# A change to a kernel

A Trainium2 kernel in raw Bass. Each change is traced through the code before it is run; then its result is given, and at the end why.

## The inputs

From the reference program:

~~~python
kernel_name = 'mk_early_fusion_embed_d1_tok_img768_r4_3b362c'
~~~

The reference program's inputs, by name, type and shape:

~~~text
x: float32 [8, 3, 128, 128]
x_txt: int32 [8, 128]
itok_BS_0_4999: int32 [8, 128]
mask_BS_i0_1: int32 [8, 128]
pos_BS: int32 [8, 128]
L0_tok_patch_w: float32 [192, 3, 16, 16]
L0_tok_patch_b: float32 [192]
L0_tok_ln_g: float32 [192]
L0_tok_ln_b: float32 [192]
L0_tok_qkv_w: float32 [192, 576]
L0_tok_qkv_b: float32 [576]
L0_tok_proj_w: float32 [192, 192]
L0_tok_proj_b: float32 [192]
L0_tok_ff1_w: float32 [192, 768]
L0_tok_ff1_b: float32 [768]
L0_tok_ff2_w: float32 [768, 192]
L0_tok_ff2_b: float32 [192]
L0_txt_word_table: float32 [30522, 192]
L0_txt_domain_table: float32 [1250, 128]
L0_txt_pos_table: float32 [128, 192]
L0_txt_type_table: float32 [2, 192]
L0_txt_proj_w: float32 [192, 128]
L0_txt_proj_b: float32 [192]
L0_txt_ln_gamma: float32 [192]
L0_txt_ln_beta: float32 [192]
L0_attn_ln1_g: float32 [192]
L0_attn_ln1_b: float32 [192]
L0_attn_attn_qkv_w: float32 [192, 576]
L0_attn_attn_qkv_b: float32 [576]
L0_attn_attn_proj_w: float32 [192, 192]
L0_attn_attn_proj_b: float32 [192]
L0_attn_ssm_qkv_w: float32 [192, 576]
L0_attn_ssm_qkv_b: float32 [576]
L0_attn_ssm_out_w: float32 [192, 192]
L0_attn_ssm_out_b: float32 [192]
L0_attn_ssm_ln_g: float32 [192]
L0_attn_ssm_ln_b: float32 [192]
L0_attn_out_w: float32 [192, 192]
L0_attn_out_b: float32 [192]
L0_attn_mlp_w1: float32 [192, 768]
L0_attn_mlp_b1: float32 [768]
L0_attn_mlp_w2: float32 [768, 192]
L0_attn_mlp_b2: float32 [192]
L0_attn_lnm_g: float32 [192]
L0_attn_lnm_b: float32 [192]
L0_ffn_gate_w: float32 [16, 192]
L0_ffn_shared_wg: float32 [2, 192, 768]
L0_ffn_shared_wu: float32 [2, 192, 768]
L0_ffn_shared_wd: float32 [2, 768, 192]
L0_ffn_wg: float32 [16, 192, 768]
L0_ffn_wu: float32 [16, 192, 768]
L0_ffn_wd: float32 [16, 768, 192]
~~~

## The kernel

This version passes the check below. Parts that the changes do not touch are left out, as marked.

~~~python
import numpy as np
import concourse.bass as bass
from concourse import mybir
from contextlib import ExitStack
F32 = mybir.dt.float32
I32 = mybir.dt.int32
U32 = mybir.dt.uint32
ALU = mybir.AluOpType
ACT = mybir.ActivationFunctionType
AX = mybir.AxisListType
B = 8
IMG = 64
TXT = 128
L = IMG + TXT
D = 192
KC = 2
DC = D // KC
FF = 768
FM = FF // 128
NH, DH = 12, 16
HG = NH // 4
NI = B * IMG
IT = NI // 128
PAIRS = B // 2
PT = 2 * L
TP = PT // 128
NT = PAIRS * TP
NTOK = B * L
QC = L // 2
E_R, E_S = 16, 2
NE = E_R + E_S
TOPK = 2
RT = (TOPK * NTOK + E_R * 127) // 128
NEG = -10000.0
WINDOW = 64
# ... lines 36 to 41 stand in the diff
                  ("tok_k_b", HG), ("tok_proj_b", KC), ("ln1_g", KC), ("ln1_b", KC), ("q_b", HG), ("k_b", HG),
                  ("q2_b", HG), ("k2_b", HG), ("attn_proj_b", KC), ("ssm_ln_g", KC), ("ssm_ln_b", KC),
                  ("lnm_g", KC), ("lnm_b", KC), ("mlp_b1", FM)]:
# ... lines 45 to 54 left out
def build(nc, a, out):
    ctx = ExitStack()
    with ctx:
        def sb(name, shape, dt=F32):
            return ctx.enter_context(nc.sbuf_tensor(name, shape, dt))
        def sem(name):
            return ctx.enter_context(nc.semaphore(name))
        ident = sb("ident", [128, 128])
        ones = sb("ones", [1, 512])
# ... lines 64 to 68 left out
        w_qk = sb("w_qk", [DC, 4, KC, HG * 128])
        w_v = sb("w_v", [DC, KC, 2 * D])
# ... lines 71 to 76 left out
        w_m1 = sb("w_m1", [DC, KC, FF])
        w_m2 = sb("w_m2", [128, FM, D])
        w_gate = sb("w_gate", [DC, KC, E_R])
        minus_half = sb("minus_half", [128, 4])
        phi_b = sb("phi_b", [128, 2 * HG])
# ... lines 82 to 90 stand in the diff
        ones_sq = sb("ones_sq", [128, 128])
# ... lines 92 to 97 stand in the diff
        PS = ctx.enter_context(nc.psum_tensor("PS", [128, 8, 512], F32))
        ld_const = sem("ld_const")
        ld_patch = sem("ld_patch")
        ld_tok = sem("ld_tok")
        ld_txt = sem("ld_txt")
        ld_attn = sem("ld_attn")
        ld_moe = sem("ld_moe")
        ld_idx = sem("ld_idx")
        gathered = [sem(f"gathered{b}") for b in range(B)]
        set_up = sem("set_up")
        vs = sem("dve_step")
        stored = sem("stored")
# ... lines 110 to 116 stand in the diff
            d_m d_cnt d_slot zeroed scattered
            e_up e_sg e_gu e_dn e_acc
            r_w0 r_w1 r_d0 r_d1 r_x0 r_x1 r_xT r_xe r_g r_sg r_u r_h r_y r_ye r_st0 r_st1 fetched0 fetched1 fetched2 final""".split()
        S = {n: sem(n) for n in names}
# ... lines 121 to 135 left out
        zA = tb("zA", [128, IT, D])
# ... lines 137 to 149 left out
        words = tb("words", [128, B, D])
# ... lines 151 to 160 left out
        x3 = sb("x3", [128, NT, D])
        w_sgu = sb("w_sgu", [DC, E_S, 2, KC, FF])
        w_sdn = sb("w_sdn", [128, E_S, FM, D])
# ... lines 164 to 176 stand in the diff
        nm = tb2("nm", [QC, 2, 2])
        pb = tb2("pb", [QC, 2, SQ + 1])
        pts = tb2("pts", [QC + 1, 2, 3 * QC])
        lin = tb2("lin", [QC, 2, L + QC])
        aoT = tb2("aoT", [128, 2, HG, PT])
        slT = tb2("slT", [DC, KC, PT])
# ... lines 183 to 189 stand in the diff
        def tb3(name, shape, dt=F32):
            return scr3.enter_context(nc.sbuf_tensor(name, shape, dt))
        lg = tb3("lg", [128, NT, E_R])
        r1 = tb3("r1", [128, 4, NT])
        mask = tb3("mask", [128, NT, E_R])
        before = tb3("before", [128, NT, E_R])
        count = tb3("count", [128, E_R])
# ... lines 197 to 208 left out
        w_rgu = tb3("w_rgu", [DC, 2, 2, KC, FF])
# ... lines 210 to 219 left out
        def col(name, i=0, n=128):
            return cols[0:n, COLS[name] + i:COLS[name] + i + 1]
        def row(name, n=D):
            return rows[0:1, ROWS[name]:ROWS[name] + n]
# ... lines 224 to 241 left out
        def _(sp):
# ... lines 243 to 248 left out
            for dst, name in ((pe_tab, "pe_tab"), (w_tff1, "w_tff1"), (w_tff2, "w_tff2"), (w_tq, "w_tq"),
                              (w_tk, "w_tk"), (w_tv, "w_tv"), (w_tproj, "w_tproj")):
                sp.dma_start(dst[:, :, :], a[name]).then_inc(ld_tok, 16)
            sp.dma_start(w_qk[:, :, :, :], a["w_qk"]).then_inc(ld_attn, 16)
            for dst, name in ((rank, "rank"), (w_v, "w_v"), (w_aproj, "w_aproj"), (w_sout, "w_sout"),
                              (w_out, "w_out"), (w_m1, "w_m1"), (w_m2, "w_m2"), (w_gate, "w_gate")):
                sp.dma_start(dst[:, :, :], a[name]).then_inc(ld_attn, 16)
            sp.dma_start(causal[:, :], a["causal"]).then_inc(ld_attn, 16)
            for dst, name in ((keep, "keep"), (pick_sum, "pick_sum"), (head_rows, "head_rows")):
                sp.dma_start(dst[:, :], a[name]).then_inc(ld_attn, 16)
            for dst, name in ((earlier, "earlier"), (steps, "steps"), (tile_no, "tile_no")):
                sp.dma_start(dst[:, :], a[name]).then_inc(ld_moe, 16)
# ... lines 261 to 268 stand in the diff
                sp.dma_start(w_sdn[:, e, :, :], a["shared_wd"][e]).then_inc(ld_moe, 16)
            sp.wait_ge(S["d_slot"], 1)
            sp.wait_ge(S["scattered"], 16 * TOPK * NT)
            def load(i, n, j):
                static = isinstance(i, int)
                if not static or i >= 2:
                    sp.wait_ge(S["r_u"], i - 1)
                at = slice(i, i + 1) if static else bass.ds(i, 1)
                e = sp.value_load(expert[0:1, at], min_val=0, max_val=E_R - 1)
                for k, name in enumerate(("wg", "wu")):
                    sp.dma_start(w_rgu[:, j, k, :, :], a[name][bass.ds(e, 1)].rearrange("o p c n -> p (o c) n")).then_inc(S[f"r_w{j}"], 16)
# ... lines 280 to 283 left out
            for s in range(3):
                sp.wait_ge(S["final"], 4 * (s + 1))
                for t in range(4 * s, 4 * s + 4):
                    p, t = divmod(t, TP)
                    if t == 0:
                        for k in range(2):
                            sp.dma_start(out[2 * p + k, 0:IMG, :], acc[IMG * k:IMG * k + IMG, TP * p, :]).then_inc(stored, 16)
                    else:
                        sp.dma_start(out[2 * p + t - 1, IMG:L, :], acc[:, TP * p + t, :]).then_inc(stored, 16)
            sp.wait_ge(stored, 16 * 2 * B)
        @block.gpsimd
        def _(pool):
            pool.memset(ones[:, :], 1.0).then_inc(set_up, 1)
            pool.memset(minus_half[:, :], -0.5).then_inc(set_up, 1)
# ... lines 298 to 304 stand in the diff
            for b in range(B):
                for j, (dst, table) in enumerate(((words, "word_table"), (types, "type_table"), (poss, "pos_table"),
                                                  (dom, "domain_table"))):
                    pool.indirect_dma_start(dst[:, b, :], None, a[table],
                                            bass.IndirectOffsetOnAxis(ap=ids[:, j, b:b + 1].bitcast(U32), axis=0)
                                            ).then_inc(gathered[b], 16)
                if b == 3:
                    for i in range(IT):
                        pool.wait_ge(S["a_ve"], i + 1)
                        pool.tensor_tensor(rs[:, i:i + 1], ve[:, i:i + 1], minus_half[:, 0:1], ALU.pow).then_inc(S["a_rs"], 1)
            for b in range(B):
                pool.wait_ge(gathered[b], 64)
                pool.tensor_tensor(types[:, b, :], types[:, b, :], poss[:, b, :], ALU.add).then_inc(S["t_tp"], 1)
            pool.wait_ge(ld_txt, 48)
            def text_gain(b):
                pool.wait_ge(S["t_z"], b + 1)
                pool.tensor_tensor(zT_[:, b % 2, :], zT_[:, b % 2, :], gam_txt[:, :], ALU.mult).then_inc(S["t_g"], 1)
                pool.wait_ge(S["t_g"], b + 1)
                pool.tensor_tensor(h_sb[:, IT + b, :], zT_[:, b % 2, :], bet_txt[:, :], ALU.add).then_inc(S["h_txt"], 1)
            for b in range(B):
                pool.wait_ge(S["t_ve"], b + 1)
                pool.tensor_tensor(rsT[:, b:b + 1], veT[:, b:b + 1], minus_half[:, 0:1], ALU.pow).then_inc(S["t_rs"], 1)
# ... lines 327 to 363 stand in the diff
                    bb, g = divmod(n, HG)
                    pool.wait_ge(S["b_rc"], it * (8 * HG) + (4 * n + 4))
                    o, d = (x[:, n % 2, :].rearrange("p (y s) -> p y s", y=2) for x in (o_raw, o_rec))
                    pool.tensor_tensor(aoT[:, :, g, IMG * bb:IMG * bb + IMG], o[:, :, 0:IMG], d[:, :, 0:IMG], ALU.mult)
                    pool.tensor_tensor(aoT[:, :, g, 128 + TXT * bb:128 + TXT * bb + TXT], o[:, :, IMG:L], d[:, :, IMG:L],
                                       ALU.mult).then_inc(S["b_ao"], 1)
                for u in range(2 * NH):
                    bb, h = divmod(u, NH)
                    if u >= 2:
                        pool.wait_ge(S["b_att"], it * (2 * NH) + (u - 1))
                    pool.tensor_tensor(qx[:, u % 2, :, :], qk[:, 0:3:2, h // 4, L * bb:L * bb + L],
                                       head_rows[:, h % 4:h % 4 + 1].rearrange("p (a b) -> p a b", a=1).broadcast_to([128, 2, L]),
                                       ALU.mult).then_inc(S["b_qx"], 1)
                    if u >= 12 and u % 4 == 0:
                        scale_group(u // 4 - 3)
                for n in range(2 * HG - 3, 2 * HG):
# ... lines 380 to 391 stand in the diff
                for k in range(TOPK):
                    pool.indirect_dma_start(x_slots, bass.IndirectOffsetOnAxis(ap=slot[:, k, t:t + 1].bitcast(U32), axis=0),
                                            x3[:, t, :], None).then_inc(S["scattered"], 16)
            def store(i, n, j):
                pool.wait_ge(S["r_ye"], i + 3)
                at = slice(i, i + 1) if isinstance(i, int) else bass.ds(i, 1)
                pool.dma_start(y_tiles[at].rearrange("o p d -> p o d"), ys[:, j:j + 1, :]).then_inc(S[f"r_st{j}"], 16)
# ... lines 399 to 407 left out
        def _(act):
            act.wait_ge(ld_const, 48)
            act.wait_ge(S["a_zT"], IT)
            for c in range(KC):
                act.activation(xT[:, c, :], PS[0:DC, 4 + c, :], ACT.Identity, bias=col("tok_ln_b", c, DC),
                               scale=col("tok_ln_g", c, DC)).then_inc(S["a_xg"], 1)
# ... lines 414 to 418 left out
            def gelu_tanh(base):
                for m in range(FM):
                    bank = m % 4 if base == 0 else 2 + m % 4
# ... lines 422 to 441 left out
            for i in range(IT):
                act.wait_ge(S["a_sub"], i + 1)
                act.activation(pA[:, i % 2, :, :], pA[:, i % 2, :, :], ACT.Exp).then_inc(S["a_exp"], 1)
# ... lines 445 to 447 left out
                act.activation(ptA[:, :, :].rearrange("p h q -> p (h q)"),
                               PS[0:IMG, 4:7, :].rearrange("p a b -> p (a b)"), ACT.Copy).then_inc(S["a_ptc"], 1)
# ... lines 450 to 484 stand in the diff
                        act.wait_ge(S["b_o"], it * (2 * NH) + (u - 1))
                    act.activation(pts[:, u % 2, :], PS[0:QC + 1, 3, 0:3 * QC], ACT.Copy).then_inc(S["b_ptc"], 1)
                def group_out(n):
# ... lines 488 to 490 left out
                    act.activation(o_raw[:, n % 2, :], PS[:, 5 + n % HG, 0:2 * L], ACT.Copy).then_inc(S["b_oc"], 1)
# ... lines 492 to 504 left out
                def gain(done, ready, dst, g_name, b_name, bank):
                    act.wait_ge(S[ready], it * TP + TP)
                    for c in range(KC):
# ... lines 508 to 519 stand in the diff
            def shared(e):
                with act.Fori(0, 3) as s:
# ... lines 522 to 553 left out
        def _(dve):
# ... lines 555 to 557 left out
            def link(ins, alone=False):
                links[0] += 1
                ins.then_inc(vs, 1)
                dve.wait_ge(vs, links[1] + links[0])
                if alone:
                    carry()
# ... lines 564 to 568 left out
            dve.tensor_scalar(phi_b[:, :], cols[:, COLS["q2_b"]:COLS["q2_b"] + 2 * HG], 1e-4, None, ALU.add)
# ... lines 570 to 607 left out
            def less_maximum(i):
                dve.wait_ge(S["a_s"], i + 1)
                sc = PS[:, 0:4, 0:HG * IMG].rearrange("p r (g k) -> p r g k", k=IMG)
                link(dve.reduce_max(mxA[:, :].rearrange("p (r g) -> p r g", r=4), sc, AX.X))
                if i >= 2:
                    dve.wait_ge(S["a_pT"], i - 1)
# ... lines 614 to 624 stand in the diff
                    dve.wait_ge(S["a_on"], i)
                link(dve.reciprocal(rcA[:, :].rearrange("p (h o) -> p h o", o=1), o[:, :, DH:DH + 1]))
                dve.tensor_tensor(oA[:, i, :, :], o[:, :, 0:DH],
                                  rcA[:, :].rearrange("p (h o) -> p h o", o=1).broadcast_to([128, NH, DH]), ALU.mult
                                  ).then_inc(S["a_on"], 1)
            for c in range(KC):
                dve.wait_ge(S["a_pj"], c + 1)
                dve.scalar_tensor_tensor(y1T[:, c, :], PS[0:DC, c, :], col("tok_proj_b", c, DC), xT[:, c, :],
                                         ALU.add, ALU.add).then_inc(S["a_x1"], 1)
            def norm(src, dst, v, r, done, n, arrive=None):
                for t in range(TP):
                    if arrive is not None:
                        link(arrive(t), True)
                    ins = dve.bn_stats(st[:, t, :], src(t))
                link(ins, True)
                for t in range(TP):
                    ins = dve.bn_aggr(mv[:, t, :], st[:, t, :])
                link(ins)
                dve.tensor_scalar(ve[:, 0:TP], mv[:, 0:TP, 1], 1e-5, None, ALU.add).then_inc(S[v], 1)
                dve.wait_ge(S[r], n + 1)
# ... lines 645 to 670 stand in the diff
                        dve.wait_ge(S["b_dn"], it * (2 * HG) + (n + 1))
                        if n >= 2:
                            dve.wait_ge(S["b_ao"], it * (2 * HG) + (n - 1))
                    at = slice(QC * quarter, QC * quarter + QC)
                    dve.reciprocal(o_rec[:, n % 2, at], PS[:, 4, at]).then_inc(S["b_rc"], 1)
                for u in range(2 * NH):
                    dve.wait_ge(S["b_s"], it * (2 * NH) + (u + 1))
# ... lines 678 to 693 left out
                dve.wait_ge(S["c_so"], it * TP + TP)
                dve.wait_ge(S["c_x3c"], it + 1)
                norm(lambda t: PS[:, t, 0:D], lambda t: z[:, t, :], "c_ve1", "c_rs1", "c_z1", it)
                for c in range(KC):
                    dve.wait_ge(S["c_pj"], it * KC + (c + 1))
# ... lines 699 to 715 stand in the diff
            dve.wait_ge(S["c_lg"], 1)
            def over(v):
                return v.rearrange("p (t o) -> p t o", o=1).broadcast_to([128, NT, E_R])
            logits = PS[:, 2, 0:NT * E_R].rearrange("p (t e) -> p t e", e=E_R)
            link(dve.reduce_max(r1[:, 0, :], logits, AX.X))
            dve.tensor_tensor(lg[:, :, :], logits, over(r1[:, 0, :]), ALU.subtract).then_inc(S["c_ls"], 1)
# ... lines 722 to 725 left out
            for k in range(TOPK):
                top, first, hot = r1[:, 2 + k, :], r1[:, 0, :], chosen[:, k, :, :]
# ... lines 728 to 745 left out
            for t in range(NT):
                dst = before[:, t + 1, :] if t + 1 < NT else count[:, :]
# ... lines 748 to 782 left out
            def routed_sum(s):
                dve.wait_ge(S[f"fetched{s}"], 16 * TOPK * 4)
                dve.wait_ge(S["e_acc"], 4 + NT + 4 * (s + 1))
                for t in range(4 * s, 4 * s + 4):
                    for k in range(TOPK):
                        ins = dve.scalar_tensor_tensor(acc[:, t, :], yg[k][:, t, :], weight[:, k, t:t + 1], acc[:, t, :],
# ... lines 789 to 803 left out
        def _(pe):
            def accumulate(dst, pairs):
                for k, (lhs, rhs) in enumerate(pairs):
                    mm = pe.matmul(dst, lhs, rhs, start=(k == 0), stop=(k == len(pairs) - 1))
                return mm
# ... lines 809 to 814 left out
            for i in range(IT):
                pe.wait_ge(S["a_z"], i + 1)
                for c in range(KC):
                    mm = pe.transpose(PS[0:DC, 4 + c, 128 * i:128 * i + 128], zA[:, i, DC * c:DC * c + DC], ident[:, :])
# ... lines 819 to 864 left out
            def img_scores(i):
                if i >= 1:
                    pe.wait_ge(S["a_sub"], i)
                for w in range(2):
                    at = 128 * i + IMG * w
                    for r in range(4):
                        for g in range(HG):
                            mm = pe.matmul(PS[IMG * w:IMG * w + IMG, r, IMG * g:IMG * g + IMG],
# ... lines 873 to 875 left out
            def img_turn_outputs(i):
                pe.wait_ge(S["a_on"], i + 1)
                for c in range(KC):
                    mm = pe.transpose(PS[0:DC, 7, 256 + 128 * c:384 + 128 * c],
# ... lines 880 to 885 left out
            for i in range(IT):
# ... lines 887 to 891 left out
                for k in range(NH):
                    mm = pe.transpose(PS[0:IMG, 4 + k // 4, 128 * (k % 4):128 * (k % 4) + 128], pA[:, i % 2, k, :],
# ... lines 894 to 899 left out
                for w in range(2):
                    for k in range(NH):
                        h = 4 * (k % HG) + k // HG
                        mm = pe.matmul(PS[IMG * w:IMG * w + IMG, 7, (DH + 1) * h:(DH + 1) * (h + 1)],
                                       ptA[:, k, IMG * w:IMG * w + IMG], tv[:, 2 * i + w, h, :], start=True, stop=True)
                mm.then_inc(S["a_o"], 1)
            img_turn_outputs(IT - 1)
            pe.wait_ge(S["a_at"], IT)
            for c in range(KC):
# ... lines 909 to 915 stand in the diff
                    pe.wait_ge(S["h_img"], i - 1)
                at = slice(128 * i, 128 * i + 128)
                dst = PS[:, 6 + i % 2, :]
                for k, (lhs, rhs) in enumerate([(h1T[:, m, at], w_tff2[:, m, :]) for m in range(FM)]
                                               + [(ones[:, 0:128], row("tok_ff2_b"))]):
                    pe.matmul(dst[:, 0:D], lhs, rhs, start=(k == 0), stop=False)
# ... lines 922 to 929 stand in the diff
                        pe.wait_ge(S[ready], it * TP + (t + 1))
# ... lines 931 to 965 stand in the diff
                    pe.wait_ge(S["b_qx"], it * (2 * NH) + (u + 1))
                    if u >= 2:
                        pe.wait_ge(S["b_cp"], it * (2 * NH) + (u - 1))
                    for q, at, k, n in ((1, 0, QC, QC), (1, QC, 0, QC + 1), (0, Q0, 0, QC)):
                        mm = pe.matmul(PS[0:QC, u % 2, at:at + n], qx[:, u % 2, 0, QC * q:QC * q + QC],
                                       qk[:, 1, g, seq + k:seq + k + n], start=True, stop=True)
                    mm.then_inc(S["b_s"], 1)
                    if u >= 1:
                        pe.wait_ge(S["b_lin"], it * (2 * NH) + u)
                    for k in range(2):
                        mm = pe.matmul(PS[0:QC, 2, L * k:L * k + L - QC * k], qk[:, 3, g, seq + QC * k:seq + QC * k + QC],
                                       qx[:, u % 2, 1, QC * k:L], start=True, stop=True)
                    mm.then_inc(S["b_att"], 1)
                def turn(u):
# ... lines 980 to 982 left out
                    for at, src in ((0, Q0), (QC, QC), (2 * QC, 0)):
                        mm = pe.transpose(PS[0:QC + 1, 3, at:at + QC], pb[:, u % 2, src:src + QC + 1], ident[0:QC, 0:QC])
                    mm.then_inc(S["b_pT"], 1)
                def values(u):
                    bb, h = divmod(u, NH)
# ... lines 988 to 995 left out
                    for k in range(2):
                        mm = pe.matmul(o[:, L + QC * k:2 * L], va[0:QC, 2 * bb + k, 1, h, :], lin[:, u % 2, L * k:L * k + L - QC * k],
# ... lines 998 to 1017 left out
                tiles = [slice(128 * t, 128 * t + 128) for t in range(TP)]
                pe.wait_ge(S["b_ao"], it * (2 * HG) + 2 * HG)
                for t in range(TP):
                    accumulate(PS[:, t, 0:D], [(aoT[:, 1, g, tiles[t]], w_sout[:, g, :]) for g in range(HG)]
                               + [(ones[:, 0:128], row("ssm_out_b"))]).then_inc(S["c_so"], 1)
                for c in range(KC):
# ... lines 1024 to 1045 stand in the diff
                                [(x3T[:, c, 128 * t:128 * t + 128], w_gate[:, c, :]) for c in range(KC)])
            mm.then_inc(S["c_lg"], 1)
            pe.wait_ge(ld_moe, 16 * (3 + 3 * E_S))
# ... lines 1049 to 1053 left out
            def shared(e):
                with pe.Fori(0, 3) as s:
                    x = x3T[:, :, bass.ds(s * 512, 512)]
                    for m in range(FM):
                        n = e * 3 * FM + m
                        pe.wait_ge(S["e_gu"], s * FM + (n + 1))
                        for k in range(2):
                            mm = accumulate(PS[:, 2 * k + m % 2, :],
# ... lines 1062 to 1071 left out
            def turn_tokens(n, j):
                pe.wait_ge(S[f"r_x{j}"], n * 16 + 16)
                for c in range(KC):
                    mm = pe.transpose(PS[0:DC, 6 + j, 128 * c:128 * c + 128], xs[:, j, DC * c:DC * c + DC], ident[:, :])
# ... lines 1076 to 1083 left out
            def up(i, n, j):
# ... lines 1085 to 1087 left out
                for k, (done, read) in enumerate((("r_g", "r_sg"), ("r_u", "r_h"))):
                    if not static or i >= 1:
                        pe.wait_ge(S[read], i)
                    for m in range(FM):
                        mm = accumulate(PS[:, 2 * k + m // 4, 128 * (m % 4):128 * (m % 4) + 128],
                                        [(w_rgu[:, j, k, c, 128 * m:128 * m + 128], xt[:, j, c, :]) for c in range(KC)])
                    mm.then_inc(S[done], 1)
                if not static or i + 1 < RT:
                    turn_tokens(n + j, 1 - j)
                if not static or i >= 1:
                    down(i - 1, n - 1 + j, 1 - j)
# ... lines 1099 to 1105 stand in the diff
        return np.ascontiguousarray(w.reshape(-1, p, w.shape[-1]).transpose(1, 0, 2))
    def spread(w):
        o = np.zeros(w.shape[:-1] + (NH, 32), f)
        o[..., :DH] = w.reshape(w.shape[:-1] + (NH, DH))
# ... lines 1110 to 1187 left out
~~~

## The check

Each version is built for the chip and then run in the instruction-level simulator with its race detector on. The run must end, and the outputs must be finite and agree with the reference within bounds. A version can fail by a data race, a semaphore race, a deadlock, NaN or inf, wrong values, a read of memory that it has not written, or a refusal by the build. The simulator fills memory that was never written with NaN and refuses most reads of bytes that still belong to an earlier tile.

## Change 1, to the kernel above

~~~diff
--- before.py
+++ after.py
@@ -36,6 +36,8 @@
 SQ = 3 * QC + 1
 Q0 = 2 * QC + 1
 HS = 32
+PROJECTIONS = ((2, 0, 3), (3, 0, 2), (2, 1, 3), (3, 1, 7), (0, 0, 6), (1, 0, 3), (0, 1, 7), (2, 2, 3), (3, 2, 7),
+               (1, 1, 2), (0, 2, 3), (1, 2, 7))
 COLS = {}
 _c = 0
 for _name, _n in [("tok_ln_g", KC), ("tok_ln_b", KC), ("tok_ff1_b", FM), ("tok_ff2_b", KC), ("tok_q_b", HG),
@@ -82,9 +84,9 @@
         zeros = sb("zeros", [128, D])
         carrier = sb("carrier", [128, 1])
         carrier_p = sb("carrier_p", [128, 1])
-        h_sb = sb("h_sb", [128, IT + B + 2, D])
+        h_sb = sb("h_sb", [128, IT + B, D])
         acc = sb("acc", [128, NT, D])
-        x3T = sb("x3T", [DC, KC, NTOK])
+        x3T = sb("x3T", [DC, KC, NTOK + PT])
         chosen = sb("chosen", [128, TOPK, NT, E_R])
         weight = sb("weight", [128, TOPK, NT])
         earlier = sb("earlier", [128, 128])
@@ -92,6 +94,10 @@
         steps = sb("steps", [128, NT])
         tile_no = sb("tile_no", [1, RT])
         st = sb("st", [128, TP, 6])
+        st_in = sb("st_in", [128, IT + B, 6])
+        mv_in = sb("mv_in", [128, IT + B, 2])
+        ve_in = sb("ve_in", [128, IT + B])
+        rs_in = sb("rs_in", [128, IT + B])
         mv = sb("mv", [128, 4, 2])
         ve = sb("ve", [128, 4])
         rs = sb("rs", [128, 4])
@@ -110,7 +116,7 @@
         names = """patch_mm a_ve a_rs a_z a_zT a_xg a_x a_ff1 a_h a_ff2 a_y a_mm a_q a_k a_vmm a_v a_s a_sub a_exp
             a_pT a_ptc a_o a_on a_oT a_at a_pj a_x1 a_hmm h_img
             t_tp t_dT t_dc t_pm t_ve t_rs t_z t_g h_txt
-            b_hp b_ve1 b_rs1 b_x b_ve2 b_rs2 b_z b_zT b_xn b_mm b_q b_k b_r b_e b_clip b_phi b_vmm b_v b_vs b_vc b_s b_att
+            p_ve1 p_rs1 p_x p_ve2 p_rs2 p_z p_zT p_xn b_xc b_mm b_q b_k b_r b_e b_clip b_phi b_vmm b_v b_vs b_vc b_s b_att
             b_cp b_nm b_ex b_pT b_ptc b_qx b_lin b_o b_oc b_dn b_rc b_ao
             c_so c_ve1 c_rs1 c_z1 c_z1T c_sl c_pj c_u c_mm c_x2 c_ve2 c_rs2 c_z2 c_z2T c_m c_ff1 c_h c_ff2 c_hx c_h2
             c_ve3 c_rs3 c_x3 c_x3T c_x3s c_lg c_ls c_ex c_cw c_x3c
@@ -164,13 +170,12 @@
         scr2 = ExitStack()
         def tb2(name, shape, dt=F32):
             return scr2.enter_context(nc.sbuf_tensor(name, shape, dt))
-        hp = tb2("hp", [128, TP, D])
-        xl = tb2("xl", [128, TP, D])
         z = tb2("z", [128, TP, D])
         xnT = tb2("xnT", [DC, KC, PT])
         qk = tb2("qk", [128, 4, HG, PT])
         hT = tb2("hT", [128, FM, PT])
-        o_raw, o_rec, ee = hT[:, 0:2, :], hT[:, 2:4, :], hT[:, 4:6, :]
+        o_raw, o_rec = hT[:, 0:2, :], hT[:, 2:4, :]
+        ee = tb2("ee", [128, 2, PT])
         va = tb2("va", [QC + 1, 4, 2, NH, HS])
         qx = tb2("qx", [128, 2, 2, L])
         sm = tb2("sm", [QC, 2, SQ + 1])
@@ -183,7 +188,6 @@
         uT = slT
         x2 = tb2("x2", [128, TP, D])
         hx = tb2("hx", [128, TP, D])
-        zn = tb2("zn", [128, TP, D])
         mT = tb2("mT", [DC, KC, PT])
         scr2.close()
         scr3 = ExitStack()
@@ -261,8 +265,7 @@
             sp.wait_ge(set_up, 3)
             sp.dma_start(x_slots.rearrange("(i p) d -> p i d", p=128),
                          zeros[:, :].rearrange("p (o d) -> p o d", o=1).broadcast_to([128, RT, D])).then_inc(S["zeroed"], 16)
-            sp.wait_ge(S["h_img"], IT)
-            sp.wait_ge(S["h_txt"], B)
+            sp.wait_ge(S["p_zT"], 3)
             for e in range(E_S):
                 sp.dma_start(w_sgu[:, e, 0, :, :], a["shared_wg"][e]).then_inc(ld_moe, 16)
                 sp.dma_start(w_sgu[:, e, 1, :, :], a["shared_wu"][e]).then_inc(ld_moe, 16)
@@ -298,7 +301,7 @@
             pool.wait_ge(set_up, 2)
             pool.memset(zeros[:, :], 0.0)
             pool.memset(ones_sq[:, :], 1.0)
-            pool.memset(h_sb[:, IT + B:IT + B + 2, :], 0.0)
+            pool.memset(x3T[:, :, NTOK:NTOK + PT], 0.0)
             pool.memset(tv[:, :, :, DH:DH + 1], 1.0).then_inc(set_up, 1)
             pool.dma_start(ids[:, :, :], a["ids"]).then_inc(ld_idx, 16)
             pool.wait_ge(ld_idx, 16)
@@ -327,37 +330,38 @@
                 if b >= 1:
                     text_gain(b - 1)
             text_gain(B - 1)
+            for n, at in enumerate((slice(IT, IT + B), slice(0, IT))):
+                for v, r in (("p_ve1", "p_rs1"), ("p_ve2", "p_rs2")):
+                    pool.wait_ge(S[v], n + 1)
+                    pool.tensor_tensor(rs_in[:, at], ve_in[:, at], minus_half[:, 0:1].broadcast_to([128, at.stop - at.start]),
+                                       ALU.pow).then_inc(S[r], 1)
             pool.wait_ge(S["h_img"], IT)
-            pool.wait_ge(S["h_txt"], B)
-            def deviations(v, r, n):
-                pool.wait_ge(S[v], n + 1)
-                pool.tensor_tensor(rs[:, 0:TP], ve[:, 0:TP], minus_half[:, 0:TP], ALU.pow).then_inc(S[r], 1)
-            def fetch_pair(n):
-                pool.tensor_copy(hp[:, 0:1, :], h_sb[:, n:n + 1, :] if isinstance(n, int) else h_sb[:, bass.ds(n, 1), :]
-                                 ).then_inc(S["b_hp"], 1)
-                pool.tensor_copy(hp[:, 1:3, :], h_sb[:, IT:IT + 2, :] if isinstance(n, int) else h_sb[:, bass.ds(n * 2 + IT, 2), :]
-                                 ).then_inc(S["b_hp"], 1)
-                deviations("b_ve1", "b_rs1", n)
-                deviations("b_ve2", "b_rs2", n)
-            fetch_pair(0)
             pool.memset(va[:, :, :, :, DH:DH + 1], 1.0)
             pool.memset(va[:, :, :, :, DH + 1:HS], 0.0).then_inc(set_up, 1)
             pool.memset(sm[:, :, :], NEG).then_inc(set_up, 1)
             pool.memset(pb[:, :, Q0 - 1:Q0], 0.0)
             pool.memset(tiny[:, :], 1e-4).then_inc(set_up, 1)
+            pool.wait_ge(S["p_xn"], 3)
+            pool.tensor_copy(xnT[:, :, :], x3T[:, :, 0:PT]).then_inc(S["b_xc"], 1)
+            pool.wait_ge(ld_attn, 13 * 16)
+            def deviations(v, r, n):
+                pool.wait_ge(S[v], n + 1)
+                pool.tensor_tensor(rs[:, 0:TP], ve[:, 0:TP], minus_half[:, 0:TP], ALU.pow).then_inc(S[r], 1)
+            def phi(n, g):
+                for ty in (2, 3):
+                    at = n * (2 * HG) + (2 * g + ty - 1)
+                    pool.wait_ge(S["b_e"], at)
+                    pool.tensor_tensor(carrier_p[:, :], minus_half[:, 0:1], minus_half[:, 1:2], ALU.add)
+                    pool.tensor_scalar(ee[:, ty - 2, :], ee[:, ty - 2, :], 1.0, None, ALU.min).then_inc(S["b_clip"], 1)
+                    pool.wait_ge(S["b_clip"], at)
+                    pool.wait_ge(S["b_r"], at)
+                    pool.tensor_tensor(qk[:, ty, g, :], qk[:, ty, g, :], ee[:, ty - 2, :], ALU.add).then_inc(S["b_phi"], 1)
+            for g in range(HG):
+                phi(0, g)
             pool.sem_inc(S["c_x3c"], 1)
             with pool.Fori(0, PAIRS) as it:
-                pool.wait_ge(ld_attn, 13 * 16)
-                n = 0
-                for g in range(HG):
-                    for ty in (2, 3):
-                        pool.wait_ge(S["b_e"], it * (2 * HG) + (n + 1))
-                        pool.tensor_tensor(carrier_p[:, :], minus_half[:, 0:1], minus_half[:, 1:2], ALU.add)
-                        pool.tensor_scalar(ee[:, ty - 2, :], ee[:, ty - 2, :], 1.0, None, ALU.min).then_inc(S["b_clip"], 1)
-                        pool.wait_ge(S["b_clip"], it * (2 * HG) + (n + 1))
-                        pool.wait_ge(S["b_r"], it * (2 * HG) + (n + 1))
-                        pool.tensor_tensor(qk[:, ty, g, :], qk[:, ty, g, :], ee[:, ty - 2, :], ALU.add).then_inc(S["b_phi"], 1)
-                        n += 1
+                pool.wait_ge(S["b_vmm"], it * 4 + 4)
+                pool.tensor_copy(xnT[:, :, :], x3T[:, :, bass.ds(it * PT + PT, PT)]).then_inc(S["b_xc"], 1)
                 pool.wait_ge(S["b_q"], it * HG + HG)
                 pool.wait_ge(S["b_phi"], it * (2 * HG) + 2 * HG)
                 def scale_group(n):
@@ -380,12 +384,14 @@
                     scale_group(n)
                 deviations("c_ve1", "c_rs1", it)
                 deviations("c_ve2", "c_rs2", it)
-                pool.tensor_tensor(hx[:, :, :], hp[:, :, :], x2[:, :, :], ALU.add).then_inc(S["c_hx"], 1)
-                pool.wait_ge(S["c_hx"], it + 1)
-                fetch_pair(it + 1)
+                phi(it + 1, 0)
+                pool.tensor_tensor(hx[:, 0:1, :], h_sb[:, bass.ds(it, 1), :], x2[:, 0:1, :], ALU.add)
+                pool.tensor_tensor(hx[:, 1:TP, :], h_sb[:, bass.ds(it * 2 + IT, 2), :], x2[:, 1:TP, :], ALU.add).then_inc(S["c_hx"], 1)
+                phi(it + 1, 1)
                 deviations("c_ve3", "c_rs3", it)
                 pool.wait_ge(S["c_x3"], it * TP + TP)
                 pool.tensor_copy(x3[:, bass.ds(it * TP, TP), :], z[:, :, :]).then_inc(S["c_x3c"], 1)
+                phi(it + 1, 2)
             pool.wait_ge(S["d_slot"], 1)
             pool.wait_ge(S["zeroed"], 16)
             for t in range(NT):
@@ -450,35 +456,47 @@
                 if i >= 1:
                     outputs_out(i - 1)
             outputs_out(IT - 1)
+            def normalised_out(n, src, lo, hi):
+                act.wait_ge(S["p_zT"], n + 1)
+                first, count = src
+                for c in range(KC):
+                    seqs = x3T[:, c, 0:NTOK].rearrange("p (b s) -> p b s", s=L)
+                    ins = act.activation(seqs[:, first:first + count, lo:hi], PS[0:DC, c, :].rearrange("p (b s) -> p b s", b=count),
+                                         ACT.Identity, bias=col("ln1_b", c, DC), scale=col("ln1_g", c, DC))
+                ins.then_inc(S["p_xn"], 1)
+            normalised_out(0, (0, 4), IMG, L)
             gelu_tanh(FM)
+            normalised_out(1, (4, 4), IMG, L)
             for i in range(IT):
                 act.wait_ge(S["a_hmm"], i + 1)
                 act.activation(h_sb[:, i, :], PS[:, 6 + i % 2, 0:D], ACT.Copy).then_inc(S["h_img"], 1)
-            act.wait_ge(set_up, 6)
-            with act.Fori(0, PAIRS) as it:
-                act.wait_ge(S["b_zT"], it * TP + TP)
-                for c in range(KC):
-                    seq = xnT[:, c, :].rearrange("p (b s) -> p b s", b=2)
-                    for lo, hi, src in ((0, IMG, PS[0:DC, c, 0:128]), (IMG, L, PS[0:DC, c, 128:PT])):
-                        act.activation(seq[:, :, lo:hi], src.rearrange("p (b s) -> p b s", b=2), ACT.Identity,
-                                       bias=col("ln1_b", c, DC), scale=col("ln1_g", c, DC)).then_inc(S["b_xn"], 1)
-                for g in range(HG):
-                    act.wait_ge(S["b_mm"], it * (4 * HG) + (4 * g + 2))
-                    act.activation(qk[:, 1, g, :], PS[:, 1, 0:PT], ACT.Identity, bias=col("k_b", g)).then_inc(S["b_k"], 1)
-                    for ty, bias in ((2, "q2_b"), (3, "k2_b")):
-                        act.wait_ge(S["b_r"], it * (2 * HG) + (2 * g + ty - 1))
-                        if g >= 1:
-                            act.wait_ge(S["b_phi"], it * (2 * HG) + (2 * (g - 1) + ty - 1))
-                        act.activation(ee[:, ty - 2, :], PS[:, ty, 0:PT], ACT.Exp, bias=col(bias, g)).then_inc(S["b_e"], 1)
+            normalised_out(2, (0, B), 0, IMG)
+            def projection_out(n, j):
+                ty, g, bank = PROJECTIONS[j]
+                if ty == 1:
+                    act.wait_ge(S["b_mm"], n * len(PROJECTIONS) + (j + 1))
+                    act.activation(qk[:, 1, g, :], PS[:, bank, 0:PT], ACT.Identity, bias=col("k_b", g)).then_inc(S["b_k"], 1)
+                elif ty >= 2:
+                    act.wait_ge(S["b_r"], n * (2 * HG) + (2 * g + ty - 1))
+                    if g >= 1:
+                        act.wait_ge(S["b_phi"], n * (2 * HG) + (2 * (g - 1) + ty - 1))
+                    act.activation(ee[:, ty - 2, :], PS[:, bank, 0:PT], ACT.Exp, bias=col(("q2_b", "k2_b")[ty - 2], g)
+                                   ).then_inc(S["b_e"], 1)
+            def values_out(n):
                 for k in range(4):
-                    act.wait_ge(S["b_vmm"], it * 4 + (k + 1))
+                    act.wait_ge(S["b_vmm"], n * 4 + (k + 1))
                     act.activation(va[0:QC, k, :, :, 0:DH].rearrange("p t h e -> p (t h) e"),
                                    PS[0:QC, 4 + k % 2, 0:2 * D].rearrange("p (h e) -> p h e", e=DH), ACT.Copy
                                    ).then_inc(S["b_v"], 1)
                 for bb in range(2):
-                    act.wait_ge(S["b_vs"], it * 2 + (bb + 1))
+                    act.wait_ge(S["b_vs"], n * 2 + (bb + 1))
                     act.activation(va[QC:QC + 1, 2 * bb, 0, :, :].rearrange("p h e -> p (h e)"), PS[QC:QC + 1, 6 + bb, 0:NH * HS],
                                    ACT.Copy).then_inc(S["b_vc"], 1)
+            act.wait_ge(set_up, 6)
+            for j in range(len(PROJECTIONS)):
+                projection_out(0, j)
+            values_out(0)
+            with act.Fori(0, PAIRS) as it:
                 def weights_out(u):
                     act.wait_ge(S["b_pT"], it * (2 * NH) + (u + 1))
                     if u >= 2:
@@ -508,12 +526,19 @@
                         act.activation(dst[:, c, :], PS[0:DC, bank + c, 0:PT], ACT.Identity, bias=col(b_name, c, DC),
                                        scale=col(g_name, c, DC)).then_inc(S[done], 1)
                 gain("c_sl", "c_z1T", slT, "ssm_ln_g", "ssm_ln_b", 4)
+                projection_out(it + 1, 0)
+                projection_out(it + 1, 1)
                 gain("c_m", "c_z2T", mT, "lnm_g", "lnm_b", 4)
+                for j in range(2, 6):
+                    projection_out(it + 1, j)
                 for m in range(FM):
                     act.wait_ge(S["c_ff1"], it * FM + (m + 1))
-                    act.activation(hT[:, m, :], PS[:, m % 4, 0:PT], ACT.Gelu, bias=col("mlp_b1", m)).then_inc(S["c_h"], 1)
+                    act.activation(hT[:, m, :], PS[:, m % 3, 0:PT], ACT.Gelu, bias=col("mlp_b1", m)).then_inc(S["c_h"], 1)
                 act.wait_ge(S["c_x3T"], it * TP + TP)
                 act.activation(x3T[:, :, bass.ds(it * PT, PT)], PS[0:DC, 0:KC, 0:PT], ACT.Copy).then_inc(S["c_x3s"], 1)
+                for j in range(6, len(PROJECTIONS)):
+                    projection_out(it + 1, j)
+                values_out(it + 1)
             act.wait_ge(S["c_ls"], 1)
             act.activation(lg[:, :, :], lg[:, :, :], ACT.Exp).then_inc(S["c_ex"], 1)
             act.wait_ge(S["c_cw"], 1)
@@ -614,11 +639,43 @@
                 dve.tensor_tensor(pA[:, i % 2, :, :].rearrange("p (r g) k -> p r g k", r=4), sc,
                                   mxA[:, :].rearrange("p (r g o) -> p r g o", r=4, o=1).broadcast_to([128, 4, HG, IMG]),
                                   ALU.subtract).then_inc(S["a_sub"], 1)
+            def tile_of(t):
+                return TP * t if t < IT else TP * ((t - IT) // 2) + 1 + (t - IT) % 2
+            def z_in(t):
+                return zA[:, t, :] if t < IT else words[:, t - IT, :]
+            def norm_statistics(src, tiles, done):
+                for t in tiles:
+                    ins = dve.bn_stats(st_in[:, t, :], src(t))
+                link(ins)
+                for t in tiles:
+                    ins = dve.bn_aggr(mv_in[:, t, :], st_in[:, t, :])
+                link(ins)
+                at = slice(tiles[0], tiles[-1] + 1)
+                dve.tensor_scalar(ve_in[:, at], mv_in[:, at, 1], 1e-5, None, ALU.add).then_inc(S[done], 1)
+            def norm_apply(src, dst, tiles, n, ready, done):
+                dve.wait_ge(S[ready], n + 1)
+                for t in tiles:
+                    dve.tensor_scalar(dst(t), src(t), mv_in[:, t, 0:1], rs_in[:, t:t + 1], ALU.subtract, ALU.mult
+                                      ).then_inc(S[done], 1)
+            def in_h(t):
+                return h_sb[:, t, :]
+            def in_acc(t):
+                return acc[:, tile_of(t), :]
+            text_tiles, image_tiles = range(IT, IT + B), range(IT)
             less_maximum(0)
             for i in range(IT):
                 if i + 1 < IT:
                     dve.wait_ge(S["a_sub"], i + 1)
                     less_maximum(i + 1)
+                if i == 0:
+                    dve.wait_ge(S["h_txt"], B)
+                    norm_statistics(in_h, text_tiles, "p_ve1")
+                elif i == 1:
+                    norm_apply(in_h, in_acc, text_tiles, 0, "p_rs1", "p_x")
+                    dve.wait_ge(S["p_x"], B)
+                    norm_statistics(in_acc, text_tiles, "p_ve2")
+                elif i == 2:
+                    norm_apply(in_acc, z_in, text_tiles, 0, "p_rs2", "p_z")
                 dve.wait_ge(S["a_o"], i + 1)
                 o = PS[:, 7, 0:NH * (DH + 1)].rearrange("p (h e) -> p h e", e=DH + 1)
                 if i >= 1:
@@ -645,26 +702,30 @@
                 for t in range(TP):
                     dve.tensor_scalar(dst(t), src(t), mv[:, t, 0:1], rs[:, t:t + 1], ALU.subtract, ALU.mult
                                       ).then_inc(S[done], 1)
-            def prepare_pair(n):
-                dve.wait_ge(S["b_hp"], n * 2 + 2)
-                norm(lambda t: hp[:, t, :], lambda t: xl[:, t, :], "b_ve1", "b_rs1", "b_x", n)
-                dve.wait_ge(S["b_x"], n * TP + TP)
-                norm(lambda t: xl[:, t, :], lambda t: zn[:, t, :], "b_ve2", "b_rs2", "b_z", n)
-            prepare_pair(0)
+            dve.wait_ge(S["h_img"], IT)
+            norm_statistics(in_h, image_tiles, "p_ve1")
+            norm_apply(in_h, in_acc, image_tiles, 1, "p_rs1", "p_x")
+            dve.wait_ge(S["p_x"], B + IT)
+            norm_statistics(in_acc, image_tiles, "p_ve2")
+            norm_apply(in_acc, z_in, image_tiles, 1, "p_rs2", "p_z")
+            def projection_out(n, j):
+                ty, g, bank = PROJECTIONS[j]
+                if ty == 1:
+                    return
+                dve.wait_ge(S["b_mm"], n * len(PROJECTIONS) + (j + 1))
+                if ty == 0:
+                    dve.tensor_scalar(qk[:, 0, g, :], PS[:, bank, 0:PT], col("q_b", g), DH ** -0.5, ALU.add, ALU.mult
+                                      ).then_inc(S["b_q"], 1)
+                else:
+                    dve.tensor_scalar(qk[:, ty, g, :], PS[:, bank, 0:PT], phi_b[:, HG * (ty - 2) + g:HG * (ty - 2) + g + 1], 1e-4,
+                                      ALU.add, ALU.max).then_inc(S["b_r"], 1)
             dve.wait_ge(set_up, 6)
             dve.wait_ge(ld_attn, 13 * 16)
+            for j in range(len(PROJECTIONS)):
+                projection_out(0, j)
             straight = links[0]
             with dve.Fori(0, PAIRS) as it:
                 links[0], links[1] = 0, it * LINKS_PER_PAIR + straight
-                for g in range(HG):
-                    dve.wait_ge(S["b_mm"], it * (4 * HG) + (4 * g + 1))
-                    dve.tensor_scalar(qk[:, 0, g, :], PS[:, 0, 0:PT], col("q_b", g), DH ** -0.5, ALU.add, ALU.mult
-                                      ).then_inc(S["b_q"], 1)
-                    for ty in (2, 3):
-                        dve.wait_ge(S["b_mm"], it * (4 * HG) + (4 * g + ty + 1))
-                        dve.tensor_scalar(qk[:, ty, g, :], PS[:, ty, 0:PT], phi_b[:, HG * (ty - 2) + g:HG * (ty - 2) + g + 1], 1e-4,
-                                          ALU.add, ALU.max
-                                          ).then_inc(S["b_r"], 1)
                 def group_reciprocals(i):
                     n, quarter = divmod(i, 4)
                     if quarter == 0:
@@ -699,17 +760,22 @@
                     dve.wait_ge(S["c_sl"], it * KC + (c + 1))
                     dve.scalar_tensor_tensor(uT[:, c, :], PS[0:DC, 6 + c, 0:PT], col("attn_proj_b", c, DC), slT[:, c, :],
                                              ALU.add, ALU.add).then_inc(S["c_u"], 1)
+                projection_out(it + 1, 0)
+                projection_out(it + 1, 1)
                 def x2_tile(t):
                     dve.wait_ge(S["c_mm"], it * TP + (t + 1))
-                    return dve.tensor_tensor(x2[:, t, :], PS[:, t, 0:D], xl[:, t, :], ALU.add)
+                    return dve.tensor_tensor(x2[:, t:t + 1, :], PS[:, t:t + 1, 0:D], acc[:, bass.ds(it * TP + t, 1), :], ALU.add)
                 norm(lambda t: x2[:, t, :], lambda t: z[:, t, :], "c_ve2", "c_rs2", "c_z2", it, x2_tile)
-                prepare_pair(it + 1)
+                for j in range(2, 7):
+                    projection_out(it + 1, j)
                 dve.wait_ge(S["c_hx"], it + 1)
                 def h2_tile(t):
                     dve.wait_ge(S["c_ff2"], it * TP + (t + 1))
                     return dve.tensor_tensor(acc[:, bass.ds(it * TP + t, 1), :], PS[:, 4 + t:5 + t, 0:D], hx[:, t:t + 1, :], ALU.add)
                 norm(lambda t: acc[:, bass.ds(it * TP + t, 1), :], lambda t: z[:, t:t + 1, :],
                      "c_ve3", "c_rs3", "c_x3", it, h2_tile)
+                for j in range(7, len(PROJECTIONS)):
+                    projection_out(it + 1, j)
                 assert links[0] == LINKS_PER_PAIR, links
             dve.wait_ge(S["c_x3c"], PAIRS + 1)
             links[0], links[1] = 0, straight + PAIRS * LINKS_PER_PAIR
@@ -909,7 +975,17 @@
                 accumulate(PS[0:DC, c, :], [(w_tproj[:, k, DC * c:DC * c + DC], aTA[:, k, :]) for k in range(KC)]
                            ).then_inc(S["a_pj"], 1)
             pe.wait_ge(S["a_x1"], KC)
+            def turn_text(n):
+                pe.wait_ge(S["p_z"], 4 * n + 4)
+                if n >= 1:
+                    pe.wait_ge(S["p_xn"], n)
+                for c in range(KC):
+                    for b in range(4 * n, 4 * n + 4):
+                        mm = pe.transpose(PS[0:DC, c, 128 * (b % 4):128 * (b % 4) + 128], words[:, b, DC * c:DC * c + DC], ident[:, :])
+                mm.then_inc(S["p_zT"], 1)
+            turn_text(0)
             tok_up(y1T, FM, 2)
+            turn_text(1)
             pe.wait_ge(S["a_h"], 2 * FM)
             for i in range(IT):
                 if i >= 2:
@@ -922,8 +998,47 @@
                 for c in range(KC):
                     mm = pe.matmul(dst[:, DC * c:DC * c + DC], y1T[:, c, at], ident[0:DC, 0:DC], start=False, stop=(c == KC - 1))
                 mm.then_inc(S["a_hmm"], 1)
+            pe.wait_ge(S["p_z"], B + IT)
+            pe.wait_ge(S["p_xn"], 2)
+            for c in range(KC):
+                for i in range(IT):
+                    mm = pe.transpose(PS[0:DC, c, 128 * i:128 * i + 128], zA[:, i, DC * c:DC * c + DC], ident[:, :])
+            mm.then_inc(S["p_zT"], 1)
+            def project(n, j):
+                ty, g, bank = PROJECTIONS[j]
+                for i in range(j):
+                    if PROJECTIONS[i][2] == bank:
+                        read = i
+                if bank in [x[2] for x in PROJECTIONS[:j]]:
+                    used_by(n, read)
+                accumulate(PS[:, bank, 0:PT], [(w_qk[:, ty, c, 128 * g:128 * g + 128], xnT[:, c, :]) for c in range(KC)]
+                           ).then_inc(S["b_mm"], 1)
+            def used_by(n, j):
+                ty, g, _ = PROJECTIONS[j]
+                if ty <= 1:
+                    pe.wait_ge(S[("b_q", "b_k")[ty]], n * HG + (g + 1))
+                else:
+                    pe.wait_ge(S["b_e"], n * (2 * HG) + (2 * g + ty - 1))
+            def project_values(n):
+                for k in range(4):
+                    if k >= 2:
+                        pe.wait_ge(S["b_v"], n * 4 + (k - 1))
+                    accumulate(PS[0:QC, 4 + k % 2, 0:2 * D],
+                               [(xnT[:, c, QC * k:QC * k + QC], w_v[:, c, :]) for c in range(KC)]
+                               + [(ones[:, 0:QC], row("v_b", 2 * D))]).then_inc(S["b_vmm"], 1)
+                pe.wait_ge(S["b_v"], n * 4 + 4)
+                for j in (9, 10, 11):
+                    used_by(n, j)
+                for bb in range(2):
+                    pe.matmul(PS[QC:QC + 1, 6 + bb, 0:NH * HS], ones_sq[0:QC, 0:1],
+                              va[0:QC, 2 * bb + 1, 0, :, :].rearrange("p h e -> p (h e)"), start=True, stop=True
+                              ).then_inc(S["b_vs"], 1)
             pe.wait_ge(set_up, 6)
             pe.wait_ge(ld_attn, 13 * 16)
+            pe.wait_ge(S["b_xc"], 1)
+            for j in range(len(PROJECTIONS)):
+                project(0, j)
+            project_values(0)
             with pe.Fori(0, PAIRS) as it:
                 def turned(z, ready, done, bank):
                     for t in range(TP):
@@ -931,35 +1046,7 @@
                         for c in range(KC):
                             mm = pe.transpose(PS[0:DC, bank + c, 128 * t:128 * t + 128], z(t)[:, DC * c:DC * c + DC], ident[:, :])
                         mm.then_inc(S[done], 1)
-                turned(lambda t: zn[:, t, :], "b_z", "b_zT", 0)
-                pe.wait_ge(S["b_xn"], it * 4 + 4)
-                for g in range(HG):
-                    for ty in range(4):
-                        if g >= 1:
-                            if ty == 0:
-                                pe.wait_ge(S["b_q"], it * HG + g)
-                            elif ty == 1:
-                                pe.wait_ge(S["b_k"], it * HG + g)
-                            else:
-                                pe.wait_ge(S["b_e"], it * (2 * HG) + (2 * g + ty - 3))
-                                pe.wait_ge(S["b_r"], it * (2 * HG) + (2 * g + ty - 3))
-                        accumulate(PS[:, ty, 0:PT], [(w_qk[:, ty, c, 128 * g:128 * g + 128], xnT[:, c, :]) for c in range(KC)]
-                                   ).then_inc(S["b_mm"], 1)
-                for k in range(4):
-                    if k >= 2:
-                        pe.wait_ge(S["b_v"], it * 4 + (k - 1))
-                    accumulate(PS[0:QC, 4 + k % 2, 0:2 * D],
-                               [(xnT[:, c, QC * k:QC * k + QC], w_v[:, c, :]) for c in range(KC)]
-                               + [(ones[:, 0:QC], row("v_b", 2 * D))]).then_inc(S["b_vmm"], 1)
-                pe.wait_ge(S["b_q"], it * HG + HG)
-                pe.wait_ge(S["b_k"], it * HG + HG)
-                pe.wait_ge(S["b_e"], it * (2 * HG) + 2 * HG)
                 pe.wait_ge(S["b_phi"], it * (2 * HG) + 2 * HG)
-                pe.wait_ge(S["b_v"], it * 4 + 4)
-                for bb in range(2):
-                    pe.matmul(PS[QC:QC + 1, 6 + bb, 0:NH * HS], ones_sq[0:QC, 0:1],
-                              va[0:QC, 2 * bb + 1, 0, :, :].rearrange("p h e -> p (h e)"), start=True, stop=True
-                              ).then_inc(S["b_vs"], 1)
                 def scores(u):
                     bb, h = divmod(u, NH)
                     g, seq = h // 4, L * bb
@@ -1024,22 +1111,39 @@
                     accumulate(PS[0:DC, 6 + c, 0:PT], [(w_aproj[:, g, DC * c:DC * c + DC], aoT[:, 0, g, :]) for g in range(HG)]
                                ).then_inc(S["c_pj"], 1)
                 turned(lambda t: z[:, t, :], "c_z1", "c_z1T", 4)
+                pe.wait_ge(S["b_xc"], it + 2)
+                project(it + 1, 0)
+                project(it + 1, 1)
                 pe.wait_ge(S["c_u"], it * KC + KC)
                 for t in range(TP):
+                    if t == 2:
+                        used_by(it + 1, 1)
                     accumulate(PS[:, t, 0:D], [(uT[:, c, tiles[t]], w_out[:, c, :]) for c in range(KC)]
                                + [(ones[:, 0:128], row("out_b"))]).then_inc(S["c_mm"], 1)
+                project(it + 1, 2)
+                project(it + 1, 3)
                 turned(lambda t: z[:, t, :], "c_z2", "c_z2T", 4)
+                project(it + 1, 4)
+                project(it + 1, 5)
                 pe.wait_ge(S["c_m"], it * KC + KC)
                 for m in range(FM):
-                    if m >= 4:
-                        pe.wait_ge(S["c_h"], it * FM + (m - 3))
-                    accumulate(PS[:, m % 4, 0:PT], [(w_m1[:, c, 128 * m:128 * m + 128], mT[:, c, :]) for c in range(KC)]
+                    if m >= 3:
+                        pe.wait_ge(S["c_h"], it * FM + (m - 2))
+                    accumulate(PS[:, m % 3, 0:PT], [(w_m1[:, c, 128 * m:128 * m + 128], mT[:, c, :]) for c in range(KC)]
                                ).then_inc(S["c_ff1"], 1)
+                project(it + 1, 6)
                 pe.wait_ge(S["c_h"], it * FM + FM)
                 for t in range(TP):
+                    if t == 2:
+                        used_by(it + 1, 4)
                     accumulate(PS[:, 4 + t, 0:D], [(hT[:, m, tiles[t]], w_m2[:, m, :]) for m in range(FM)]
                                + [(ones[:, 0:128], row("mlp_b2"))]).then_inc(S["c_ff2"], 1)
+                project(it + 1, 7)
+                project(it + 1, 8)
                 turned(lambda t: z[:, t, :], "c_x3", "c_x3T", 0)
+                for j in range(9, len(PROJECTIONS)):
+                    project(it + 1, j)
+                project_values(it + 1)
                 pe.wait_ge(S["c_x3s"], it + 1)
             for t in range(NT):
                 mm = accumulate(PS[:, 2, E_R * t:E_R * t + E_R],
@@ -1099,7 +1203,7 @@
             in_order(up)(pe, 1, 2)
             down(RT - 1, (RT - 1) // 2, (RT - 1) % 2)
             shared(1)
-LINKS_PER_PAIR = 16
+LINKS_PER_PAIR = 12
 def layout(i):
     f = np.float32
     def chunks(w, p):
~~~

### Trace

1. The hunks in order.
- PROJECTIONS: twelve (type, group, bank) triples.
- Persistent SBUF: `h_sb` loses two rows, `x3T` gains PT columns, `st_in`, `mv_in`, `ve_in`, `rs_in` are added.
- Semaphores: `p_*` and `b_xc` replace `b_hp`, `b_ve1`, ..., `b_xn`.
- Scratch: `hp`, `xl`, `zn` go; `ee` gets its own bytes instead of `hT[:, 4:6]`.
- SP: the shared-weight loads wait `p_zT` 3.
- Pool: memset of the x3T tail, `rs_in` powers, the `xnT` copy, and `phi` spread over the loop.
- ACT: `normalised_out`, `projection_out`, `values_out`; MLP banks `m % 3`.
- DVE: input norms inside and after the image loop, projections for it+1, `acc` read in place of `xl`.
- PE: `turn_text`, image transposes, `project`, `project_values`, `used_by`.
- LINKS_PER_PAIR: 16 to 12.

2. Link count. A norm without `arrive` links twice; one with it links 3 + 2 = 5. The old pair had 2 + 5 + 5 + 2 + 2 = 16. The new one has c_z1 2, c_z2 5, c_x3 5, which is 12. `straight = links[0]` is taken after the new straight-line links, so it includes them.

3. Input statistics. Text tiles are 4..11, images 0..3. DVE raises `p_ve1` to 1 at i=0, `p_ve2` to 1 at i=1, then both to 2. Pool waits in the order ve1 1, ve2 1, ve1 2, ve2 2. Can the second statistics overwrite `mv_in` while it is read? `dve.wait_ge(S["p_x"], B)` and later `B + IT` stand before them. `rs_in` is rewritten only after `p_ve2`, which follows that wait. `broadcast_to([128, 8])` and `[128, 4]` match their outputs.

4. Could `dve.wait_ge(S["h_txt"], B)` at i=0 deadlock? The text chain needs `t_ve` and `t_z` from DVE. No text step is in the printed attention loop or after it, so they lie in the omitted lines before it. Pool's text loop waits on those and its own `t_g`. No cycle shows.

5. Transposes before the pairs. `turn_text(0)` writes banks 0 and 1 after `a_x1`, so DVE has read them. `tok_up` at base 2 uses banks 2..5. `turn_text(1)` waits `p_xn` 1; the image group waits `p_xn` 2 and `p_z` 12. ACT issues out(0), gelu, out(1), the h_img copies, out(2), consistent with the PE. Text places 4 × 128 columns at IMG:L; images place 8 × 64 at 0:IMG. All 1536 columns are filled. `p_xn` 3 guards Pool's first read; the tail is Pool's memset.

6. Scratch reuse: `words` and `zA` belong to the first scratch. Last text transposes precede the h_img matmuls on the PE, whose matmuls complete in order, so `h_img` IT covers `words`. But Pool can memset `va` while DVE writes `zA`. Do these overlap? After the first scratch come x3 9216, w_sgu 24576 and w_sdn 9216, 43008 bytes. Then z 2304, xnT 3072, qk 18432, hT 9216, ee 3072 put `va` 79104 bytes past the base. `zA` follows the token and patch weights in omitted lines. The named weights sum to some 20 to 40 KB, so `zA` appears to lie far below `va`, probably under w_sgu or w_sdn. Their loads wait `p_zT` 3, which follows its last read.

7. `acc` as old `xl`: `tile_of` gives 0, 3, 6, 9 for images and 1, 2, 4, 5, ... for text. For it=1 the read is tiles 3, 4, 5, and `h2_tile` writes each only after `x2_tile` read it on DVE. `hx` reads `h_sb` rows it and 4+2it; at it=3 rows 10, 11, inside 12. `c_ve2` orders `x2` before `hx`, and DVE's `c_hx` wait protects `x2` from the next pair.

8. `xnT`: Pool waits `b_vmm` 4it+4, copies columns (it+1)·384, and raises `b_xc` to it+2. PE waits exactly it+2. At it=0 that is 4 then 2; at it=3, 16 then 5, with source 1536..1919, the zeroed tail. `c_x3s` at it overwrites only columns already copied one pair earlier.

9. Counts. b_e rises at j=0,1,2,3,7,8 as 1..6, b_q at 4,6,10, b_k at 5,9,11. `used_by` targets 2g+ty-1 or g+1 agree. Bank 3 sequence j0, j2, j5, j7, j10 and bank 7 sequence j3, j6, j8, j11 each wait on the previous reader. b_e follows b_r, so both DVE and ACT have left the bank.

10. Banks inside pair it. j0 takes bank 3 after attention; j1 takes bank 2 after `c_z1`, whose norm read c_so. c_mm t=2 waits j1's b_e. j3 and j4 use banks 7 and 6 after `c_u`. The MLP uses 0..2, with `c_h` m-2 from m=3. ff2 t=2 uses bank 6 after b_q of j4. The c_x3 turn uses 0,1 after all `c_h`. j9 takes bank 2. Values use 4,5 after `c_x3`, which means ff2 was read. Sums in 6,7 wait j9..j11, and b_q 3 covers j4. The next scores wait `c_x3s`.

11. Cycles. PE j5 needs b_e of j2, which needs phi(it+1,0) and DVE j2; both stand after c_ve2 and before the hx wait. DVE j6 needs the PE after MLP1, which needs ACT j2..j5 and then gelu. Pool's phi(it+1,1) needs j2, j3 only, so `c_ve3` is reached. ACT j7 follows `c_x3s`; DVE j7 follows the last norm. No loop closes. ACT at g=0 has no `b_phi` wait, but PE waited `b_phi` 6it+6 before the scores that ACT consumed.

12. After the loop, `phi(4,2)` on Pool follows `c_x3c`, and DVE waits only `c_x3c` PAIRS+1. It touches qk types 2, 3 of group 2 (17664..19199 and 22272..23807 from the second scratch's base) and ee at 33024..36095. The printed third scratch begins with lg, r1, mask, before, count, 2560 bytes. `w_rgu`, 24576 bytes, follows some omitted tensors, and its load waits `d_slot` and `scattered`, increments of DMAs that Pool issues behind phi(4,2). Should a large tensor written by DVE or ACT stand before `w_rgu`, a race is possible; those lines are left out. c_lg covers PE's last xnT reads and, through `used_by` 9..11, ACT's qk writes.

13. Space: scratch two loses 6912 and gains 3072; persistent grows by 3072 + 480 - 1536 = 2016. The whole total cannot be formed. New operands are SBUF for Pool, and SBUF or PSUM for ACT, DVE and PE.

14. Weighing: counts, banks and waits agree in first, middle and last pairs. The riskiest new access is the trailing phi(4,2) over bytes reused by routing; `sp.wait_ge(S["scattered"], 16 * TOPK * NT)` closes the likely overlap, while hidden layout leaves a residual race. The forecast is a pass, with a data race next.

Verdict before the run: it passes the check (chance of passing: 69 in 100).

### Result

The version failed with a data race.

~~~text
RaceCondition: Single-core race (core 0)
WRITE(w_rgu) without proper synchronization with prior op WRITE(qk) which is Pool instruction #352, but this WRITE is only synchronized with Pool instructions through #351. The current op is SDMA packets on HWDGE queue of SP (qSPDynamicHW) engines 0,1,2,3,4,5,6,7,8,9,10,11,12,13,14,15 (#41 on engine 0).
Prior Instruction I-689 :  PL TensorTensor wait:S[b_r]>=R[Pool_tmp_682] out=[dt.float32@qk_set+4224:[[4608, 128], [1, 384]]] in=[dt.float32@qk_set+4224:[[4608, 128], [1, 384]], dt.float32@ee_set+384:[[768, 128], [1, 384]]] op=AluOpType.add  update:S[b_phi]++1
Current Instruction I-123 :  SP DMACopy out=[dt.float32@w_rgu_set+3072:[[6144, 96], [1, 1536]], R64[SP_bcreg0_lo:SP_bcreg0_hi]] in=[dt.float32@in_wg_set:R[SP_tmp_121][[1536, 96], [1, 1536]], R64[SP_bcreg0_lo:SP_bcreg0_hi]] queue=qSPDynamicHW mode=Copy oob_is_err=True cce_op=AluOpType.bypass single_packet=False ant_dge_precooked=True  update:S[r_w1]+=16
~~~

## Trying a fix

SP's load of `w_rgu` slot j=1 (`r_w1`, offset 3072) meets Pool instruction #352. Its `qk` offset 4224 is 11 * 384: type 3, group 2, the last add of `phi(4, 2)` after pair 3. SP is ordered only through #351. The change put `phi(it + 1, 2)` behind the `c_x3c` copy, and nobody waits for its final `b_phi`. Step 12 let `scattered` cover it, but a DMA issued behind an add does not show that the add finished. The repair must order that add before third-scratch use. `b_phi` ends at 6 + 4 * 6 = 30. A DVE wait beside `c_x3c` precedes routing, and likely reaches ACT, Pool's scatters and SP through `c_ls` and `d_slot`; a wait on Pool alone would leave the routing writes of DVE and ACT unordered.

~~~diff
--- before.py
+++ after.py
@@ -779,4 +779,5 @@
                 assert links[0] == LINKS_PER_PAIR, links
             dve.wait_ge(S["c_x3c"], PAIRS + 1)
+            dve.wait_ge(S["b_phi"], (PAIRS + 1) * (2 * HG))
             links[0], links[1] = 0, straight + PAIRS * LINKS_PER_PAIR
             dve.wait_ge(S["c_lg"], 1)
~~~

The wait for 30 counts every `phi` add, so `d_slot`, and SP behind it, follow #352. It cannot close a cycle: Pool's last adds need DVE's j7 and j8 and ACT's exponentials, all before this wait in their streams. No increment of `b_phi` follows, and space and link counts stay. The remaining risk is another unwaited trailing write, such as ACT's last `va` rows (`b_vc`), though ACT's later `c_ex` likely covers them. A pass is expected. Chance of passing: 82 in 100.

The patched version passed the check.

The pass confirms that the missing order on `b_phi` was the only fault this check still found; the patched version was not run on a chip. The patch cures it and keeps the whole change. It gives up only the overlap of the last `phi` with the start of routing. The order reaches ACT by the printed `c_ls` wait; the way to SP through `d_slot` rests on left-out lines, as the try's "likely" admits. The `b_vc` risk is likewise a guess.

## Why change 1 failed

The message carries the deciding rule, and the Trainium skill's GPSIMD page agrees: an instruction's completion gates what waits on its semaphore, and does not hold back the next Pool instruction.

In the earlier passing kernel every add stood inside its own pair, before the PE's `b_phi` wait for that pair.

Whether a chip would be harmed is not run and not settled. Routing and 24 scatters lie between the two writes.

The trace in hindsight. Step 12 named the right instruction and the right tensors, and noted that the DVE waits only for `c_x3c`. Steps 12 and 14 then took issue after the add as proof that the add was complete. A scatter's semaphore reports the scatter and what Pool had waited for, not this add.

Counting the printed waits on `b_phi` would have shown the gap: the PE's and Pool's stop at 24, and ACT's `n * (2 * HG) + (2 * (g - 1) + ty - 1)` peaks at 28, for n = 4, g = 2, ty = 3. Step 9 checked `b_e`, `b_q` and `b_k` but not the last value of `b_phi`.

The residual race in step 12, with a tensor written by the DVE or ACT, has the same missing wait. In the patched version the DVE wait orders the DVE's routing writes, and ACT's write of `lg` through `c_ls`.

To carry over. When work for the next pair is moved into a loop, its last trip leaves results that nobody consumes: compare each semaphore's final value with the highest wait on it before the scratch is reused. Where the wait falls short, look for another wait or an explicit drain that orders the last work; without one there is a race if that work is compute and another engine or a DMA overwrites its bytes. A DMA issued later by Pool does not stand in for that wait where the work is compute, unless Pool itself waited for the work or drained before it issued the DMA.
